# A change to a kernel

A Trainium2 kernel in Tile for eight cores. Each change is traced through the code before it is run; then its result is given, and at the end why.

## The inputs

From the reference program:

~~~python
kernel_name = 'mk_cond_resid_d4_seqx_r4_3834bb'
~~~

The reference program's inputs, by name, type and shape, before any split over the cores:

~~~text
x: bfloat16 [32, 256, 256]
cond_1024: bfloat16 [32, 256]
L0_cond_Wx: bfloat16 [256, 256]
L0_cond_Wh: bfloat16 [256, 256]
L1_cond_W: bfloat16 [256, 256]
L1_cond_V: bfloat16 [256, 256]
L1_cond_alpha: bfloat16 [256]
L2_cond_W_router: bfloat16 [8, 512]
L2_cond_router_bias: bfloat16 [8]
L2_cond_s_w1: bfloat16 [2, 512, 256]
L2_cond_s_w3: bfloat16 [2, 512, 256]
L2_cond_s_w2: bfloat16 [2, 256, 512]
L2_cond_r_w1: bfloat16 [8, 256, 256]
L2_cond_r_w2: bfloat16 [8, 256, 256]
L3_cond_conv_b: bfloat16 [256]
L3_cond_Wp: bfloat16 [256, 128]
L3_cond_bp: bfloat16 [128]
L3_cond_Ws: bfloat16 [256, 64]
L3_cond_bs: bfloat16 [64]
L3_cond_A_log: bfloat16 [64]
L3_cond_dt_log: bfloat16 [64]
L3_cond_Wo: bfloat16 [64, 256]
L3_cond_bo: bfloat16 [256]
~~~

## The kernel

This version passes the check below. Parts that the changes do not touch are left out, as marked.

~~~python
import math
import numpy as np
import concourse.bass as bass
from concourse import mybir
from concourse.masks import make_identity
BF = mybir.dt.bfloat16
F32 = mybir.dt.float32
U32 = mybir.dt.uint32
OP = mybir.AluOpType
ACT = mybir.ActivationFunctionType
PSUM = bass.MemoryType.PSUM
ET = mybir.EngineType
T = 256
NB = 4
GEN = 128
NC = 16
CL = T // NC
WARM = 8
NJ = CL + WARM + 1
CHUNKS = [24] + [32] * 6 + [24, 16]
PE_NS, DVE_NS, ACT_NS, POOL_NS = 420.0, 270.0, 480.0, 520.0
ALPHA_LO = float(np.float32(np.exp(-1.0 / 5.0)))
ALPHA_HI = float(np.float32(np.exp(-1.0 / 25.0)))
def input_shard_spec():
    return {"x": (("core_a", "core_b", "hbm"), None, None)}
def kernel(tc, ins, outs):
# ... lines 27 to 29 left out
    with (
        tc.tile_pool(name="const", bufs=1) as const,
        tc.tile_pool(name="stage", bufs=2) as stage,
        tc.tile_pool(name="work", bufs=3) as work,
        tc.tile_pool(name="psl1", bufs=1, space=PSUM) as psl1,
        tc.tile_pool(name="psw", bufs=5, space=PSUM) as psw,
        tc.tile_pool(name="psa", bufs=1, space=PSUM) as psa,
        tc.manual_schedule(engines={ET.PE, ET.DVE, ET.Activation, ET.Pool}),
    ):
        MM = nc.tensor.matmul
        def mm(o, l, r, start):
            MM(o, lhsT=l, rhs=r, start=start, stop=True, skip_group_check=True)
        warm = const.tile([1, 8], F32, name="warm")
        nc.gpsimd.memset(warm[:], 0.0)
        nc.scalar.activation(out=warm[:], in_=warm[:], func=ACT.Tanh)
        ident = const.tile([128, 128], BF, name="ident")
        make_identity(nc, ident[:])
        cpx = const.tile([128, 128], BF, name="ones")
        nc.vector.memset(cpx[:], 1.0)
        negone = const.tile([1, 128], BF, name="negone")
        nc.vector.memset(negone[:], -1.0)
        onerow = const.tile([1, 512], BF, name="onerow")
        nc.vector.memset(onerow[:], 1.0)
        def load_nat(eng, name, ap, shape):
            t = const.tile(shape, BF, name=name)
            eng.dma_start(out=t[:], in_=ap)
            return t
        Wx_n = load_nat(nc.sync, "Wx_n", ins["L0_cond_Wx"].rearrange("(k p) m -> p k m", p=128), [128, 2, 256])
        Wh_n = load_nat(nc.scalar, "Wh_n", ins["L0_cond_Wh"].rearrange("(k p) m -> p k m", p=128), [128, 2, 256])
        xtok = const.tile([128, 2, NB, 256], BF, name="xtok")
# ... lines 60 to 62 left out
        cown = const.tile([NB, 256], BF, name="cown")
# ... lines 64 to 66 left out
        alp = const.tile([128, 2], BF, name="alp")
        nc.scalar.dma_start(out=alp[:], in_=ins["L1_cond_alpha"].rearrange("(k p) -> p k", p=128))
        P = [psl1.tile([128, GEN // 2, 2, NB], F32, name=f"P{i}") for i in range(2)]
        def l1_init():
            for p in range(2):
                mm(P[p][:].rearrange("p a b c -> p (a b c)"), negone[:], onerow[:], True)
        l1_init()
        def tpose(srcs, dst, np_=128, nf=128):
            n = len(srcs)
            ps = psw.tile([128, 8, 128], BF, name="tp", tag="w")
            for i, s in enumerate(srcs):
                nc.tensor.transpose(ps[:nf, i, :np_], s, ident[:np_, :np_])
            h = n // 2
            nc.scalar.copy(out=dst[:, :h], in_=ps[:nf, :h, :np_])
            nc.vector.tensor_copy(out=dst[:, h:], in_=ps[:nf, h:n, :np_])
        WxT = const.tile([128, 2, 256], BF, name="WxT")
        WhT = const.tile([128, 2, 256], BF, name="WhT")
        WT = const.tile([128, 2, 256], BF, name="WT")
        xT = const.tile([128, 2, T + WARM, NB], BF, name="xT")
        nc.gpsimd.memset(xT[:, :, T:], 0.0)
        HH = const.tile([128, 2, NJ, NC, NB], BF, name="HH")
        nc.gpsimd.memset(HH[:, :, 0], 0.0)
        S = const.tile([128, 2, T + 1, NB], BF, name="S")
        def tr_sq(src, dst):
            tpose([src[:, m, k * 128:(k + 1) * 128] for k in range(2) for m in range(2)],
                  dst[:].rearrange("p k (m c) -> p (k m) c", m=2))
# ... lines 93 to 96 left out
        condT = const.tile([128, 2, NB], BF, name="condT")
# ... lines 98 to 105 left out
        a2 = const.tile([128, 2], F32, name="a2")
        nc.vector.tensor_scalar(out=a2[:], in0=alp[:], scalar1=ALPHA_LO, scalar2=ALPHA_HI, op0=OP.max, op1=OP.min)
        om = const.tile([128, 2], F32, name="om")
        nc.vector.tensor_scalar(out=om[:], in0=a2[:], scalar1=-1.0, scalar2=1.0, op0=OP.mult, op1=OP.add)
        c2 = const.tile([128, 2], F32, name="c2")
        nc.vector.reciprocal(out=c2[:], in_=om[:])
        nc.vector.tensor_tensor(out=c2[:], in0=c2[:], in1=a2[:], op=OP.mult)
        chi = const.tile([128, 2], BF, name="chi")
        nc.vector.tensor_copy(out=chi[:], in_=c2[:])
        nchi = const.tile([128, 2], F32, name="nchi")
        nc.vector.tensor_scalar(out=nchi[:], in0=chi[:], scalar1=-1.0, scalar2=None, op0=OP.mult)
        A = const.tile([128, 2, NB], F32, name="A")
        n0 = const.tile([128, 2, NB], F32, name="n0")
        offd = const.tile([128, 128], BF, name="offd")
        nc.vector.tensor_scalar(out=offd[:], in0=ident[:], scalar1=-1.0, scalar2=1.0, op0=OP.mult, op1=OP.add)
        for m in range(2):
# ... lines 122 to 125 left out
            nc.vector.tensor_tensor(out=blk, in0=blk, in1=offd[:], op=OP.mult)
            nc.vector.scalar_tensor_tensor(out=blk, in0=ident[:], scalar=nchi[:, m:m + 1], in1=blk, op0=OP.mult, op1=OP.add)
        class Op:
            __slots__ = ("eng", "cost", "fn", "deps", "step", "acq", "rel", "after")
            def __init__(self, eng, cost, fn, deps, acq, rel, after):
                self.eng, self.cost, self.fn = eng, cost, fn
                self.deps, self.acq, self.rel, self.after = deps, acq, rel, after
                self.step = None
        LAG = {"pe": 2, "dve": 2, "act": 1, "pool": 1}
        queue = []
        free = {"w": 3, "acc": 1}
        debt = {"pe": 0.0, "dve": 0.0, "act": 0.0, "pool": 0.0}
        def add(eng, cost, fn, deps=(), acq=None, rel=None, after=0, front=False):
            op = Op(eng, cost, fn, [d for d in deps if d is not None], acq, rel, after)
            queue.insert(0 if front else len(queue), op)
            return op
        def ready(op, step):
            if step < op.after:
                return False
            for d in op.deps:
                if d.step is None:
                    return False
                if d.eng == op.eng:
                    lag = 1 if op.eng == "dve" else 0
                else:
                    lag = LAG[op.eng]
                if step < d.step + lag:
                    return False
            return op.acq is None or free[op.acq] > 0
        def fill(step, budget):
            for e in debt:
                debt[e] = min(0.0, debt[e]) + budget[e]
            progress = True
            while progress:
                progress = False
                keep = []
                for op in queue:
                    if debt[op.eng] > 0 and ready(op, step):
                        if op.acq:
                            free[op.acq] -= 1
                        op.fn()
                        op.step = step
                        debt[op.eng] -= op.cost
                        if op.rel:
                            free[op.rel] += 1
                        progress = True
                    else:
                        keep.append(op)
                queue[:] = keep
        def hsl(t):
            if t < NJ - 1:
                return t, 0
            c = (t - WARM) // CL
            return t - CL * c, c
        def h_runs(t0, n):
            runs = []
            for t in range(t0, t0 + n):
                j, c = hsl(t)
                if runs and runs[-1][2] == c and runs[-1][1] + runs[-1][3] == j:
                    runs[-1][3] += 1
                else:
                    runs.append([t, j, c, 1])
            return runs
        def l0_step(j):
            ps = psw.tile([128, 2, NC, NB], F32, name="l0ps", tag="w")
            first = True
            for m in range(2):
                for k in range(2):
                    mm(ps[:, m], WxT[:, k, m * 128:(m + 1) * 128], xT[:, k, j:j + CL * (NC - 1) + 1:CL, :], first)
                    first = False
            for m in range(2):
                for k in range(2):
                    mm(ps[:, m], WhT[:, k, m * 128:(m + 1) * 128], HH[:, k, j], False)
            nc.scalar.activation(out=HH[:, :, j + 1], in_=ps[:], func=ACT.Tanh)
        nbuf = [n0]
        def l1_fill(t0, n, src):
            if src == "x":
                parts = [(t0, n)]
            else:
                parts = []
                t = t0
                while t < t0 + n:
                    e = min(t0 + n, NJ - 1) if t < NJ - 1 else min(t0 + n, ((t - WARM) // CL + 1) * CL + WARM)
                    while hsl(t)[0] == WARM and hsl(t)[1] and e + CL <= t0 + n:
                        e += CL
                    parts.append((t, e - t))
                    t = e
            for (ts, cnt) in parts:
                j, c = hsl(ts)
                for p in range(2):
                    i0 = ((ts % GEN) + p) // 2
                    for k in range(2):
                        if src == "x":
                            r = xT[:, k, ts + p:ts + cnt:2, :]
                        elif cnt > CL and ts >= NJ - 1:
                            r = HH[:, k, WARM + p:WARM + CL:2, c:c + cnt // CL, :].rearrange("p j c b -> p c j b")
                        else:
                            r = HH[:, k, j + p:j + cnt:2, c, :]
                        for m in range(2):
                            mm(P[p][:, i0:i0 + cnt // 2, m, :], WT[:, k, m * 128:(m + 1) * 128], r, False)
        def l1_step(t):
            Pt = P[t % 2][:, (t % GEN) // 2]
            for i in range(4):
                m, k = i // 2, i % 2
                mm(Pt[:, m], V_n[:, k, m * 128:(m + 1) * 128], S[:, k, t], False)
            no = nbuf[0]
            nc.vector.tensor_tensor(out=S[:, :, t + 1, :], in0=Pt, in1=no[:], op=OP.is_gt)
            if t + 1 < T:
                d = work.tile([128, 2, NB], F32, name="l1d")
                nc.vector.tensor_tensor(out=d[:], in0=no[:], in1=Pt, op=OP.subtract)
                nn = work.tile([128, 2, NB], F32, name="l1n")
                nc.vector.tensor_tensor(out=nn[:], in0=d[:], in1=A[:], op=OP.mult)
                nbuf[0] = nn
        w = {}
        deps = {}
        def q_tpose(srcs, dst, np_=128, nf=128, out_dt=BF):
            n = len(srcs)
            box = {}
            def first():
                box["ps"] = psw.tile([128, 8, 128], BF, name="tp", tag="w")
            op = None
            for i, s in enumerate(srcs):
                def go(i=i, s=s):
                    if i == 0:
                        first()
                    nc.tensor.transpose(box["ps"][:nf, i, :np_], s, ident[:np_, :np_])
                op = add("pe", 107, go, [op], acq="w" if i == 0 else None)
            h = n // 2
            e1 = add("act", 160 + 0.83 * h * np_, lambda: nc.scalar.copy(out=dst[:, :h], in_=box["ps"][:nf, :h, :np_]), [op])
            return add("dve", 66 + 1.04 * (n - h) * np_, lambda: nc.vector.tensor_copy(out=dst[:, h:], in_=box["ps"][:nf, h:n, :np_]), [op, e1], rel="w")
        def setup_dma():
            w["s1"] = load_nat(nc.sync, "s1", ins["L2_cond_s_w1"].rearrange("e (g p) d -> p (e g) d", p=128), [128, 8, 256])
            w["call"] = load_nat(nc.sync, "call", ins["cond_1024"][:, :], [32, 256])
            w["Wp"] = load_nat(nc.sync, "Wp", ins["L3_cond_Wp"].rearrange("(k p) n -> p k n", p=128), [128, 2, 128])
            w["s3"] = load_nat(nc.sync, "s3", ins["L2_cond_s_w3"].rearrange("e (g p) d -> p (e g) d", p=128), [128, 8, 256])
            w["wr"] = load_nat(nc.sync, "wr", ins["L2_cond_W_router"][:, :], [8, 512])
            w["cb"] = load_nat(nc.sync, "cb", ins["L3_cond_conv_b"].rearrange("(k p) -> p k", p=128), [128, 2])
            w["bp"] = load_nat(nc.sync, "bp", ins["L3_cond_bp"].rearrange("(p o) -> p o", o=1), [128, 1])
            w["r1"] = load_nat(nc.sync, "r1", ins["L2_cond_r_w1"].rearrange("e (g p) d -> p (e g) d", p=128), [128, 16, 256])
            rb = const.tile([128, 8], BF, name="rb")
            nc.sync.dma_start(out=rb[:], in_=ins["L2_cond_router_bias"].rearrange("(o e) -> o e", o=1).to_broadcast([128, 8]))
            w["rbn"] = rb
            io = nc.inline_tensor(np.broadcast_to(np.arange(8, dtype=np.float32), (128, 8)).copy())
            iota = const.tile([128, 8], F32, name="iota")
            nc.sync.dma_start(out=iota[:], in_=io[:])
            w["iota"] = iota
            Wo = const.tile([65, 256], BF, name="Wo")
            nc.sync.dma_start(out=Wo[0:64], in_=ins["L3_cond_Wo"][:, :])
            nc.sync.dma_start(out=Wo[64:65], in_=ins["L3_cond_bo"].rearrange("(o d) -> o d", o=1))
            w["Wo"] = Wo
            w["bs"] = load_nat(nc.sync, "bs", ins["L3_cond_bs"].rearrange("(p o) -> p o", o=1), [64, 1])
            w["al"] = load_nat(nc.sync, "al", ins["L3_cond_A_log"].rearrange("(p o) -> p o", o=1), [64, 1])
            w["dl"] = load_nat(nc.sync, "dl", ins["L3_cond_dt_log"].rearrange("(p o) -> p o", o=1), [64, 1])
            w["Ws"] = load_nat(nc.sync, "Ws", ins["L3_cond_Ws"].rearrange("(k p) n -> p k n", p=128), [128, 2, 64])
            w["s2"] = load_nat(nc.sync, "s2", ins["L2_cond_s_w2"].rearrange("e (g p) f -> p (e g) f", p=128), [128, 4, 512])
            w["r2"] = load_nat(nc.sync, "r2", ins["L2_cond_r_w2"].rearrange("e (g p) f -> p (e g) f", p=128), [128, 16, 256])
        def setup_l2():
            s1T = const.tile([128, 2, 8, 128], BF, name="s1T")
            s3T = const.tile([128, 2, 8, 128], BF, name="s3T")
            s2T = const.tile([128, 2, 4, 2, 128], BF, name="s2T")
            r1T = const.tile([128, 2, 16, 128], BF, name="r1T")
            r2T = const.tile([128, 8, 2, 2, 128], BF, name="r2T")
            wrT = const.tile([128, 4, 8], BF, name="wrT")
            w.update(s1T=s1T, s3T=s3T, s2T=s2T, r1T=r1T, r2T=r2T, wrT=wrT)
            def grp(src, dst, k, ng):
                o = None
                for g in range(0, ng, 4):
                    o = q_tpose([src[:, g + i, k * 128:(k + 1) * 128] for i in range(4)], dst[:, k, g:g + 4])
                return o
# ... lines 295 to 302 left out
            condR = const.tile([128, 2, 32, NB], BF, name="condR")
            rbf = const.tile([128, 8], F32, name="rbf")
            be = const.tile([128, 8], F32, name="be")
# ... lines 306 to 310 left out
        def setup_l3():
            cT = const.tile([128, 2, 32], F32, name="cT")
            M = const.tile([128, 32, 2, 128], BF, name="M")
            pb = const.tile([128, 1], F32, name="pb")
            dt = const.tile([64, 1], F32, name="dt")
            spA = const.tile([64, 1], F32, name="spA")
            dec = const.tile([64, 1], F32, name="dec")
            dbs = const.tile([64, 1], F32, name="dbs")
            decT = const.tile([64, NB, 32], F32, name="decT")
            decS = {n: const.tile([64, NB, n], F32, name=f"decT{n}") for n in sorted(set(CHUNKS)) if n != 32}
            x3f = const.tile([128, 2, (31 + T) * NB], BF, name="x3f")
            st0 = const.tile([64, NB, 1], F32, name="st0")
# ... lines 323 to 332 left out
            def pbm():
                box["ps"] = psw.tile([128, 512], F32, name="pbp", tag="w")
                for kt in range(2):
                    mm(box["ps"][:, 0:1], w["Wp"][:, kt], w["cb"][:, kt:kt + 1], kt == 0)
            o = add("pe", 60, pbm, acq="w", after=12)
            o1 = add("dve", 80, lambda: nc.vector.tensor_tensor(out=pb[:], in0=box["ps"][:, 0:1], in1=w["bp"][:], op=OP.add), [o], rel="w")
            def sp():
                nc.scalar.activation(out=dt[:], in_=w["dl"][:], func=ACT.Softplus)
                nc.scalar.activation(out=spA[:], in_=w["al"][:], func=ACT.Softplus)
            o2 = add("act", 2900, sp, after=NJ)
            def d1():
                nc.gpsimd.tensor_tensor(out=dec[:], in0=spA[:], in1=dt[:], op=OP.mult)
                nc.gpsimd.tensor_scalar(out=dec[:], in0=dec[:], scalar1=-1.0, scalar2=1.0, op0=OP.mult, op1=OP.add)
                nc.gpsimd.tensor_tensor(out=dbs[:], in0=dt[:], in1=w["bs"][:], op=OP.mult)
                nc.gpsimd.tensor_scalar(out=decT[:].rearrange("p b t -> p (b t)"), in0=cpx[:64, :128], scalar1=dec[:], scalar2=None, op0=OP.mult)
                nc.gpsimd.memset(decT[:, :, 0:1], 0.0)
                for n, d in decS.items():
                    nc.gpsimd.tensor_copy(out=d[:], in_=decT[:, :, 0:n])
            o3 = add("pool", 1500, d1, [o2])
            deps["l3c"] = [o1, o2, o3]
        l2_done = [None, None, None]
        l3_done = [None, None, None]
        def l2(t0, n, after):
            N = n * NB
# ... lines 357 to 359 left out
            x1 = work.tile([128, 2, n, NB], BF, name="x1")
            x2 = work.tile([128, 2, N], BF, name="x2")
# ... lines 362 to 370 left out
            def out_mm(m, lhs, rhs):
                if state["first"]:
                    box["acc"] = psa.tile([128, 2, N], F32, name="acc")
                mm(box["acc"][:, m], lhs, rhs, state["first"])
                state["first"] = False
            def up(wT, base, key, wd):
                prev = None
                for f in range(4):
                    for k in range(2):
                        def go(f=f, k=k):
                            if f == 0 and k == 0:
                                box[key] = psw.tile([128, 4, N], F32, name="hA", tag="w")
                            mm(box[key][:, f], wT[:, k, base + f], x2[:, k], f == 0 and k == 0)
                        prev = add("pe", c_w, go, ox + wd + [prev], acq="w" if f == 0 and k == 0 else None)
                return prev
            def rt():
                box["lg"] = psw.tile([128, 512], F32, name="lg", tag="w")
                for k in range(2):
                    mm(box["lg"][:N, 0:8], x2[:, k], w["wrT"][:, k], k == 0)
                for k in range(2):
                    mm(box["lg"][:N, 0:8], w["condR"][:, k, 0:n].rearrange("p t b -> p (t b)"), w["wrT"][:, 2 + k], False)
            olg = add("pe", 130, rt, ox + [deps["wr"], deps["rb"]], acq="w")
            sm8 = {}
            for nm in ("nx", "ex", "sg", "sel", "m8", "g0", "g1", "sm"):
                sm8[nm] = work.tile([128, 8], F32, name=nm)
            i8 = work.tile([128, 8], U32, name="i8")
            fi = work.tile([128, 2], F32, name="fi")
            one = {nm: work.tile([128, 1], F32, name=nm) for nm in ("den", "ok", "nok", "ri")}
            gt = work.tile([128, 8], BF, name="gt")
            gb = work.tile([128, 8, N], BF, name="gb")
            nx, ex, sg, sel, m8, g0, g1, sm = (sm8[k][:N] for k in ("nx", "ex", "sg", "sel", "m8", "g0", "g1", "sm"))
            den, ok, nok, ri = (one[k][:N] for k in ("den", "ok", "nok", "ri"))
            V = nc.vector
            r = add("dve", 80, lambda: V.tensor_scalar(out=nx, in0=box["lg"][:N, 0:8], scalar1=-1.0, scalar2=None, op0=OP.mult), [olg], rel="w")
            r = add("pool", 1600, lambda: nc.gpsimd.tensor_tensor(out=ex, in0=w["be"][:N], in1=nx, op=OP.pow), [r])
            r = add("dve", 80, lambda: V.tensor_scalar(out=ex, in0=ex, scalar1=1.0, scalar2=None, op0=OP.add), [r])
            r = add("dve", 80, lambda: V.reciprocal(out=sg, in_=ex), [r])
            r = add("dve", 80, lambda: V.tensor_tensor(out=sel, in0=sg, in1=w["rb"][:N], op=OP.add), [r])
# ... lines 409 to 421 left out
            th = [work.tile([128, 4, N], F32, name=f"th{e}") for e in range(2)]
            sl = [work.tile([128, 4, N], BF, name=f"sl{e}") for e in range(2)]
            pr = [work.tile([128, 4, N], BF, name=f"pr{e}") for e in range(2)]
            ge = [work.tile([128, 2, 2, N], BF, name=f"ge{e}") for e in range(4)]
            gg = [work.tile([128, 2, 2, N], BF, name=f"gg{e}") for e in range(4)]
            hb = [work.tile([128, 4, N], BF, name=f"hb{e}") for e in range(2)]
            opr = []
            for e in range(2):
                a = up(w["s1T"], e * 4, ("A", e), deps["s1"])
                a = add("act", 160 + 0.83 * 4 * N, lambda e=e: nc.scalar.activation(out=th[e][:], in_=box[("A", e)][:], func=ACT.Tanh, scale=0.5), [a])
                b = up(w["s3T"], e * 4, ("B", e), deps["s3"])
                last = None
                for f in range(4):
                    last = add("dve", 66 + 1.04 * N, lambda e=e, f=f: V.scalar_tensor_tensor(
                        out=sl[e][:, f], in0=th[e][:, f], scalar=1.0, in1=box[("A", e)][:, f], op0=OP.add, op1=OP.mult), [a], rel="w" if f == 3 else None)
                    if tail:
                        opr.append(add("dve", 66 + 1.04 * N, lambda e=e, f=f: V.scalar_tensor_tensor(
                            out=pr[e][:, f], in0=box[("B", e)][:, f], scalar=0.0625, in1=sl[e][:, f], op0=OP.mult, op1=OP.mult), [b, last], rel="w" if f == 3 else None))
                    else:
                        if f == 0:
                            b = add("act", 160 + 0.83 * 4 * N, lambda e=e: nc.scalar.mul(out=hb[e][:], in_=box[("B", e)][:], mul=0.0625), [b], rel="w")
                        opr.append(add("pool", 130 + 1.7 * N, lambda e=e, f=f: nc.gpsimd.tensor_tensor(
                            out=pr[e][:, f], in0=hb[e][:, f], in1=sl[e][:, f], op=OP.mult), [b, last]))
            oge = []
            for e in range(0, 8, 2):
                a = up(w["r1T"], e * 2, ("R", e), deps["r1"])
                oge.append(add("act", 160 + 0.83 * 4 * N, lambda e=e: nc.scalar.activation(
                    out=ge[e // 2][:].rearrange("p a b n -> p (a b) n"), in_=box[("R", e)][:], func=ACT.Gelu), [a], rel="w"))
            ogb = []
            for q in range(2):
                def bc(q=q):
                    box["gp", q] = psw.tile([128, 4, N], F32, name="gp", tag="w")
                    for e in range(4):
                        mm(box["gp", q][:, e], gt[:N, q * 4 + e:q * 4 + e + 1].to_broadcast([N, 128]), ident[:N, :N], e == 0)
                o = add("pe", 4 * c_w, bc, [ogt], acq="w")
                ogb.append(add("act", 160 + 0.83 * 4 * N, lambda q=q: nc.scalar.copy(out=gb[:, q * 4:q * 4 + 4], in_=box["gp", q][:]), [o], rel="w"))
            ogg = []
# ... lines 459 to 466 left out
            for k in range(2):
                prev = add("pe", c_w, lambda k=k: out_mm(k, ident[:], x2[:, k]), ox + [prev], acq="acc" if k == 0 else None)
            for e in range(2):
                for f in range(4):
                    for m in range(2):
                        prev = add("pe", c_w, lambda e=e, f=f, m=m: out_mm(m, w["s2T"][:, e, f, m], pr[e][:, f]), [opr[e * 4 + f], prev] + deps["s2"])
            for e in range(8):
                for f in range(2):
                    for m in range(2):
                        prev = add("pe", c_w, lambda e=e, f=f, m=m: out_mm(m, w["r2T"][:, e, f, m], gg[e // 2][:, e % 2, f]), [ogg[e], prev] + deps["r2"])
            c0 = (31 + t0) * NB
            l2_done.append(add("act", 160 + 0.83 * 2 * N, lambda: nc.scalar.copy(out=w["x3f"][:, :, c0:c0 + N], in_=box["acc"][:]), [prev], rel="acc"))
            return l2_done[-1]
        l3_prev = [None]
        def l3(t0, n, ox3):
            N = n * NB
            V = nc.vector
# ... lines 484 to 487 left out
            ct = work.tile([64, N], BF, name="ct")
            bt = work.tile([64, N], F32, name="bt")
            us = work.tile([64, N], F32, name="us")
            z = work.tile([64, NB, n], F32, name="z")
            st = work.tile([64, NB, n], F32, name="st", bufs=3)
            y = work.tile([65, n, NB], BF, name="y")
            mine = work.tile([128, 256], BF, name="mine")
            every = work.tile([128, 8, 256], BF, name="every")
            def upm():
                box["up"] = psw.tile([128, 512], F32, name="up", tag="w")
                for kt in range(2):
                    mm(box["up"][:64, :N], w["Ws"][:, kt], x3f[:, kt, c0:c0 + N], kt == 0)
            o = add("pe", 2 * c_w, upm, [ox3], acq="w")
            o3 = l3_done[-3]
            ou = add("act", 160 + 0.83 * N, lambda: nc.scalar.activation(
                out=us[:], in_=box["up"][:64, :N], func=ACT.Identity, bias=w["dbs"][:], scale=w["dt"][:]), [o, o3] + deps["l3c"], rel="w")
            prev = None
            for k in range(32):
                for kt in range(2):
                    def go(k=k, kt=kt):
                        if k == 0 and kt == 0:
                            box["pj"] = psw.tile([128, 512], F32, name="pj", tag="w")
                        mm(box["pj"][:, :N], w["M"][:, k, kt], x3f[:, kt, (t0 + k) * NB:(t0 + k) * NB + N], k == 0 and kt == 0)
                    prev = add("pe", c_w, go, [ox3 if k > 31 - n else l2_done[-2], prev] + deps["M"], acq="w" if k == 0 and kt == 0 else None)
            def acts():
                nc.scalar.activation(out=ct[:], in_=box["pj"][64:128, :N], func=ACT.Tanh, bias=w["pb"][64:128])
                nc.scalar.activation(out=bt[:], in_=box["pj"][0:64, :N], func=ACT.Softplus, bias=w["pb"][0:64])
            oa = add("act", 320 + 1.67 * N + 2600, acts, [prev, o3] + deps["l3c"], rel="w")
            oz = add("dve", 66 + 1.04 * N, lambda: V.tensor_tensor(
                out=z[:], in0=bt[:].rearrange("p (t b) -> p b t", b=NB), in1=us[:].rearrange("p (t b) -> p b t", b=NB), op=OP.mult), [oa, ou])
            pst = w["st"]
            oz = add("dve", 140, lambda: V.scalar_tensor_tensor(
# ... lines 520 to 525 left out
            om = add("pool", 100, lambda: nc.gpsimd.memset(y[64:65], 1.0), [prev])
            oy = add("dve", 66 + 1.04 * N, lambda: V.tensor_tensor(
                out=y[0:64], in0=st[:].rearrange("p b t -> p t b"), in1=ct[:].rearrange("p (t b) -> p t b", b=NB), op=OP.mult), [osc])
            def om1():
                box["op"] = psw.tile([128, 512], F32, name="op", tag="w")
                for kt in range(2):
                    mm(box["op"][:N, kt * 128:(kt + 1) * 128], x3f[:, kt, c0:c0 + N], ident[:], kt == 0)
            oo = add("pe", 2 * c_w, om1, [oa, oy], acq="w")
            oo = add("pe", 150, lambda: mm(box["op"][:N, 0:256], y[:].rearrange("p t b -> p (t b)"), w["Wo"][:], False), [oy, oo, om])
            oe = add("act", 160 + 213, lambda: nc.scalar.copy(out=mine[:N], in_=box["op"][:N, 0:256]), [oo], rel="w")
            def send():
                with tc.collective(replica_groups=[list(range(8))], shared_outs=[every[:N]], sems=1) as cc:
                    (recv,) = cc.sems
                    cc.remote_dma_broadcast_einops(every[:N], mine[:N], remote_sem=recv, repeat="R p f -> S p R f")
                    cc.wait_inc(recv, 16, acquire=[every[:N]])
                for rr in range(8):
                    nc.sync.dma_start(out=out[rr * NB:(rr + 1) * NB, t0:t0 + n, :].rearrange("b t d -> t b d"), in_=every[:N, rr])
# ... lines 543 to 547 left out
        t0 = 0
# ... lines 549 to 551 left out
        LEAD = 3
        fills = {t: 2 for t in range(0, NJ - 1, 2)}
        fills.update({NJ - 1: 40, 64: 64, 128: 64, 192: 64})
        xfills = {0: 8, 8: 56, 64: 64, 128: 64, 192: 64}
        ci = 0
        j = 0
        step = 0
        budget = dict(pe=PE_NS, dve=DVE_NS, act=ACT_NS, pool=POOL_NS)
        budget0 = dict(pe=270.0, dve=330.0, act=400.0, pool=POOL_NS)
        for t in range(-LEAD, T):
            if j < NJ - 1:
                l0_step(j)
                j += 1
                if j == NJ - 1:
                    free["w"] += 2
            if t >= 0:
                if t and t % GEN == 0:
                    l1_init()
                if t in xfills:
                    l1_fill(t, xfills[t], "x")
                if t in fills:
                    l1_fill(t, fills[t], "h")
                l1_step(t)
                while ci < len(bounds) and bounds[ci][0] + bounds[ci][1] <= t + 12:
# ... lines 576 to 579 left out
            fill(t, budget0 if j < NJ - 1 else budget)
        t = T
        big = dict(pe=700.0, dve=700.0, act=700.0, pool=700.0)
        while queue:
            fill(t, big)
            t += 1
            assert t < 3 * T, [(q.eng, q.cost, q.after, [d.step for d in q.deps], q.acq) for q in queue[:4]]
~~~

## The check

Each version is built for the chip and then run in the instruction-level simulator with its race detector on. The run must end, and the outputs must be finite and agree with the reference within bounds. A version can fail by a data race, a semaphore race, a deadlock, NaN or inf, wrong values, a read of memory that it has not written, or a refusal by the build. The simulator fills memory that was never written with NaN and refuses most reads of bytes that still belong to an earlier tile. Tile gives a tile its slot at its first write; tiles of one tag take their slots in the order in which the code first writes them, while other ready work may be reordered; a deadlock over slots is found when the kernel is built. The race detector takes semaphore waits and drains, with what follows from them, as order. Queue order serves between TensorE's matmuls and transposes, except in the row-tile case below; on another engine it does not order a compute instruction's write after an earlier compute instruction's read, whatever the distance. It also counts as data races, when nothing orders them, two engines on one PSUM bank and 32-partition quadrant, reads included; two matmuls from different row tiles of one tiling mode into one bank and quadrant; and two Pool instructions in which different Q7 cores both read or both write the same 16 partitions, the cores being counted from each operand's start partition. A wait on an engine's compute instruction covers its earlier compute instructions. Most reads of SBUF or PSUM bytes last written under another tensor's name are refused, padding included.

## Change 1, to the kernel above

~~~diff
--- before.py
+++ after.py
@@ -18,7 +18,6 @@
 WARM = 8
 NJ = CL + WARM + 1
 CHUNKS = [24] + [32] * 6 + [24, 16]
-PE_NS, DVE_NS, ACT_NS, POOL_NS = 420.0, 270.0, 480.0, 520.0
 ALPHA_LO = float(np.float32(np.exp(-1.0 / 5.0)))
 ALPHA_HI = float(np.float32(np.exp(-1.0 / 25.0)))
 def input_shard_spec():
@@ -32,7 +31,7 @@
         tc.tile_pool(name="stage", bufs=2) as stage,
         tc.tile_pool(name="work", bufs=3) as work,
         tc.tile_pool(name="psl1", bufs=1, space=PSUM) as psl1,
-        tc.tile_pool(name="psw", bufs=5, space=PSUM) as psw,
+        tc.tile_pool(name="psw", bufs=1, space=PSUM) as psw,
         tc.tile_pool(name="psa", bufs=1, space=PSUM) as psa,
         tc.manual_schedule(engines={ET.PE, ET.DVE, ET.Activation, ET.Pool}),
     ):
@@ -71,9 +70,17 @@
             for p in range(2):
                 mm(P[p][:].rearrange("p a b c -> p (a b c)"), negone[:], onerow[:], True)
         l1_init()
+        banks = [psw.tile([128, 512], F32, name=f"bank{i}") for i in range(5)]
+        bank_free = [0.0] * 5
+        def grab(until):
+            i = min(range(5), key=lambda q: bank_free[q])
+            bank_free[i] = until
+            return banks[i]
+        lead_n = [-1000.0]
         def tpose(srcs, dst, np_=128, nf=128):
             n = len(srcs)
-            ps = psw.tile([128, 8, 128], BF, name="tp", tag="w")
+            lead_n[0] += 1
+            ps = grab(lead_n[0])[:].bitcast(BF).rearrange("p (a n) -> p a n", n=128)
             for i, s in enumerate(srcs):
                 nc.tensor.transpose(ps[:nf, i, :np_], s, ident[:np_, :np_])
             h = n // 2
@@ -126,52 +133,70 @@
             nc.vector.tensor_tensor(out=blk, in0=blk, in1=offd[:], op=OP.mult)
             nc.vector.scalar_tensor_tensor(out=blk, in0=ident[:], scalar=nchi[:, m:m + 1], in1=blk, op0=OP.mult, op1=OP.add)
         class Op:
-            __slots__ = ("eng", "cost", "fn", "deps", "step", "acq", "rel", "after")
+            __slots__ = ("eng", "cost", "fn", "deps", "end", "acq", "rel", "after", "bank")
             def __init__(self, eng, cost, fn, deps, acq, rel, after):
                 self.eng, self.cost, self.fn = eng, cost, fn
                 self.deps, self.acq, self.rel, self.after = deps, acq, rel, after
-                self.step = None
-        LAG = {"pe": 2, "dve": 2, "act": 1, "pool": 1}
+                self.end = None
+                self.bank = None
+        LAT = {"pe": 250.0, "dve": 170.0, "act": 210.0, "pool": 210.0}
+        BUSY = 1e9
         queue = []
-        free = {"w": 3, "acc": 1}
-        debt = {"pe": 0.0, "dve": 0.0, "act": 0.0, "pool": 0.0}
-        def add(eng, cost, fn, deps=(), acq=None, rel=None, after=0, front=False):
+        clock = {"pe": 0.0, "dve": 0.0, "act": 0.0, "pool": 0.0}
+        acc_free = [0.0]
+        cur = [None]
+        def bank():
+            return banks[cur[0].bank]
+        def add(eng, cost, fn, deps=(), acq=None, rel=None, after=-1000, front=False):
             op = Op(eng, cost, fn, [d for d in deps if d is not None], acq, rel, after)
             queue.insert(0 if front else len(queue), op)
             return op
-        def ready(op, step):
+        def start_of(op, step):
             if step < op.after:
-                return False
+                return None
+            t = clock[op.eng]
             for d in op.deps:
-                if d.step is None:
-                    return False
-                if d.eng == op.eng:
-                    lag = 1 if op.eng == "dve" else 0
+                if d.end is None:
+                    return None
+                t = max(t, d.end + (LAT[d.eng] if d.eng != op.eng else (60.0 if op.eng != "pe" else 0.0)))
+            if op.acq == "w":
+                t = max(t, min(bank_free))
+            elif op.acq == "acc":
+                t = max(t, acc_free[0])
+            return t if t < BUSY else None
+        def issue(op, t):
+            queue.remove(op)
+            if op.acq == "w":
+                op.bank = min(range(5), key=lambda q: bank_free[q])
+                bank_free[op.bank] = BUSY
+            elif op.acq == "acc":
+                acc_free[0] = BUSY
+            cur[0] = op
+            op.fn()
+            op.end = t + op.cost
+            clock[op.eng] = op.end
+            if op.rel is not None:
+                if op.rel.acq == "w":
+                    bank_free[op.rel.bank] = op.end + LAT[op.eng]
                 else:
-                    lag = LAG[op.eng]
-                if step < d.step + lag:
-                    return False
-            return op.acq is None or free[op.acq] > 0
-        def fill(step, budget):
-            for e in debt:
-                debt[e] = min(0.0, debt[e]) + budget[e]
-            progress = True
-            while progress:
-                progress = False
-                keep = []
+                    acc_free[0] = op.end + LAT[op.eng]
+        def fill(step, limit):
+            while True:
+                best, bt = None, BUSY
+                seen = set()
                 for op in queue:
-                    if debt[op.eng] > 0 and ready(op, step):
-                        if op.acq:
-                            free[op.acq] -= 1
-                        op.fn()
-                        op.step = step
-                        debt[op.eng] -= op.cost
-                        if op.rel:
-                            free[op.rel] += 1
-                        progress = True
-                    else:
-                        keep.append(op)
-                queue[:] = keep
+                    if op.eng in seen:
+                        continue
+                    t = start_of(op, step)
+                    if t is None or t + (op.cost if op.eng in ("pe", "dve") else 0.0) > limit[op.eng]:
+                        continue
+                    if t < bt:
+                        best, bt = op, t
+                    if t <= clock[op.eng]:
+                        seen.add(op.eng)
+                if best is None:
+                    return
+                issue(best, bt)
         def hsl(t):
             if t < NJ - 1:
                 return t, 0
@@ -187,7 +212,7 @@
                     runs.append([t, j, c, 1])
             return runs
         def l0_step(j):
-            ps = psw.tile([128, 2, NC, NB], F32, name="l0ps", tag="w")
+            ps = grab(clock["pe"] + 900.0)[:, 0:2 * NC * NB].rearrange("p (m c b) -> p m c b", m=2, c=NC)
             first = True
             for m in range(2):
                 for k in range(2):
@@ -198,7 +223,7 @@
                     mm(ps[:, m], WhT[:, k, m * 128:(m + 1) * 128], HH[:, k, j], False)
             nc.scalar.activation(out=HH[:, :, j + 1], in_=ps[:], func=ACT.Tanh)
         nbuf = [n0]
-        def l1_fill(t0, n, src):
+        def l1_fill(t0, n, src, par=(0, 1)):
             if src == "x":
                 parts = [(t0, n)]
             else:
@@ -212,7 +237,7 @@
                     t = e
             for (ts, cnt) in parts:
                 j, c = hsl(ts)
-                for p in range(2):
+                for p in par:
                     i0 = ((ts % GEN) + p) // 2
                     for k in range(2):
                         if src == "x":
@@ -241,18 +266,17 @@
         def q_tpose(srcs, dst, np_=128, nf=128, out_dt=BF):
             n = len(srcs)
             box = {}
-            def first():
-                box["ps"] = psw.tile([128, 8, 128], BF, name="tp", tag="w")
-            op = None
+            op = acq = None
             for i, s in enumerate(srcs):
                 def go(i=i, s=s):
                     if i == 0:
-                        first()
+                        box["ps"] = bank()[:].bitcast(BF).rearrange("p (a n) -> p a n", n=128)
                     nc.tensor.transpose(box["ps"][:nf, i, :np_], s, ident[:np_, :np_])
-                op = add("pe", 107, go, [op], acq="w" if i == 0 else None)
+                op = add("pe", 80, go, [op], acq="w" if i == 0 else None)
+                acq = acq or op
             h = n // 2
             e1 = add("act", 160 + 0.83 * h * np_, lambda: nc.scalar.copy(out=dst[:, :h], in_=box["ps"][:nf, :h, :np_]), [op])
-            return add("dve", 66 + 1.04 * (n - h) * np_, lambda: nc.vector.tensor_copy(out=dst[:, h:], in_=box["ps"][:nf, h:n, :np_]), [op, e1], rel="w")
+            return add("dve", 66 + 1.04 * (n - h) * np_, lambda: nc.vector.tensor_copy(out=dst[:, h:], in_=box["ps"][:nf, h:n, :np_]), [op, e1], rel=acq)
         def setup_dma():
             w["s1"] = load_nat(nc.sync, "s1", ins["L2_cond_s_w1"].rearrange("e (g p) d -> p (e g) d", p=128), [128, 8, 256])
             w["call"] = load_nat(nc.sync, "call", ins["cond_1024"][:, :], [32, 256])
@@ -331,11 +355,11 @@
             deps["M"] = ms
             box = {}
             def pbm():
-                box["ps"] = psw.tile([128, 512], F32, name="pbp", tag="w")
+                box["ps"] = bank()
                 for kt in range(2):
                     mm(box["ps"][:, 0:1], w["Wp"][:, kt], w["cb"][:, kt:kt + 1], kt == 0)
             o = add("pe", 60, pbm, acq="w", after=12)
-            o1 = add("dve", 80, lambda: nc.vector.tensor_tensor(out=pb[:], in0=box["ps"][:, 0:1], in1=w["bp"][:], op=OP.add), [o], rel="w")
+            o1 = add("dve", 80, lambda: nc.vector.tensor_tensor(out=pb[:], in0=box["ps"][:, 0:1], in1=w["bp"][:], op=OP.add), [o], rel=o)
             def sp():
                 nc.scalar.activation(out=dt[:], in_=w["dl"][:], func=ACT.Softplus)
                 nc.scalar.activation(out=spA[:], in_=w["al"][:], func=ACT.Softplus)
@@ -374,17 +398,18 @@
                 mm(box["acc"][:, m], lhs, rhs, state["first"])
                 state["first"] = False
             def up(wT, base, key, wd):
-                prev = None
+                prev = acq = None
                 for f in range(4):
                     for k in range(2):
                         def go(f=f, k=k):
                             if f == 0 and k == 0:
-                                box[key] = psw.tile([128, 4, N], F32, name="hA", tag="w")
+                                box[key] = bank()[:, 0:4 * N].rearrange("p (a n) -> p a n", a=4)
                             mm(box[key][:, f], wT[:, k, base + f], x2[:, k], f == 0 and k == 0)
                         prev = add("pe", c_w, go, ox + wd + [prev], acq="w" if f == 0 and k == 0 else None)
-                return prev
+                        acq = acq or prev
+                return prev, acq
             def rt():
-                box["lg"] = psw.tile([128, 512], F32, name="lg", tag="w")
+                box["lg"] = bank()
                 for k in range(2):
                     mm(box["lg"][:N, 0:8], x2[:, k], w["wrT"][:, k], k == 0)
                 for k in range(2):
@@ -401,7 +426,7 @@
             nx, ex, sg, sel, m8, g0, g1, sm = (sm8[k][:N] for k in ("nx", "ex", "sg", "sel", "m8", "g0", "g1", "sm"))
             den, ok, nok, ri = (one[k][:N] for k in ("den", "ok", "nok", "ri"))
             V = nc.vector
-            r = add("dve", 80, lambda: V.tensor_scalar(out=nx, in0=box["lg"][:N, 0:8], scalar1=-1.0, scalar2=None, op0=OP.mult), [olg], rel="w")
+            r = add("dve", 80, lambda: V.tensor_scalar(out=nx, in0=box["lg"][:N, 0:8], scalar1=-1.0, scalar2=None, op0=OP.mult), [olg], rel=olg)
             r = add("pool", 1600, lambda: nc.gpsimd.tensor_tensor(out=ex, in0=w["be"][:N], in1=nx, op=OP.pow), [r])
             r = add("dve", 80, lambda: V.tensor_scalar(out=ex, in0=ex, scalar1=1.0, scalar2=None, op0=OP.add), [r])
             r = add("dve", 80, lambda: V.reciprocal(out=sg, in_=ex), [r])
@@ -427,34 +452,34 @@
             hb = [work.tile([128, 4, N], BF, name=f"hb{e}") for e in range(2)]
             opr = []
             for e in range(2):
-                a = up(w["s1T"], e * 4, ("A", e), deps["s1"])
+                a, qa = up(w["s1T"], e * 4, ("A", e), deps["s1"])
                 a = add("act", 160 + 0.83 * 4 * N, lambda e=e: nc.scalar.activation(out=th[e][:], in_=box[("A", e)][:], func=ACT.Tanh, scale=0.5), [a])
-                b = up(w["s3T"], e * 4, ("B", e), deps["s3"])
+                b, qb = up(w["s3T"], e * 4, ("B", e), deps["s3"])
                 last = None
                 for f in range(4):
                     last = add("dve", 66 + 1.04 * N, lambda e=e, f=f: V.scalar_tensor_tensor(
-                        out=sl[e][:, f], in0=th[e][:, f], scalar=1.0, in1=box[("A", e)][:, f], op0=OP.add, op1=OP.mult), [a], rel="w" if f == 3 else None)
+                        out=sl[e][:, f], in0=th[e][:, f], scalar=1.0, in1=box[("A", e)][:, f], op0=OP.add, op1=OP.mult), [a], rel=qa if f == 3 else None)
                     if tail:
                         opr.append(add("dve", 66 + 1.04 * N, lambda e=e, f=f: V.scalar_tensor_tensor(
-                            out=pr[e][:, f], in0=box[("B", e)][:, f], scalar=0.0625, in1=sl[e][:, f], op0=OP.mult, op1=OP.mult), [b, last], rel="w" if f == 3 else None))
+                            out=pr[e][:, f], in0=box[("B", e)][:, f], scalar=0.0625, in1=sl[e][:, f], op0=OP.mult, op1=OP.mult), [b, last], rel=qb if f == 3 else None))
                     else:
                         if f == 0:
-                            b = add("act", 160 + 0.83 * 4 * N, lambda e=e: nc.scalar.mul(out=hb[e][:], in_=box[("B", e)][:], mul=0.0625), [b], rel="w")
+                            b = add("act", 160 + 0.83 * 4 * N, lambda e=e: nc.scalar.mul(out=hb[e][:], in_=box[("B", e)][:], mul=0.0625), [b], rel=qb)
                         opr.append(add("pool", 130 + 1.7 * N, lambda e=e, f=f: nc.gpsimd.tensor_tensor(
                             out=pr[e][:, f], in0=hb[e][:, f], in1=sl[e][:, f], op=OP.mult), [b, last]))
             oge = []
             for e in range(0, 8, 2):
-                a = up(w["r1T"], e * 2, ("R", e), deps["r1"])
+                a, qa = up(w["r1T"], e * 2, ("R", e), deps["r1"])
                 oge.append(add("act", 160 + 0.83 * 4 * N, lambda e=e: nc.scalar.activation(
-                    out=ge[e // 2][:].rearrange("p a b n -> p (a b) n"), in_=box[("R", e)][:], func=ACT.Gelu), [a], rel="w"))
+                    out=ge[e // 2][:].rearrange("p a b n -> p (a b) n"), in_=box[("R", e)][:], func=ACT.Gelu), [a], rel=qa))
             ogb = []
             for q in range(2):
                 def bc(q=q):
-                    box["gp", q] = psw.tile([128, 4, N], F32, name="gp", tag="w")
+                    box["gp", q] = bank()[:, 0:4 * N].rearrange("p (a n) -> p a n", a=4)
                     for e in range(4):
                         mm(box["gp", q][:, e], gt[:N, q * 4 + e:q * 4 + e + 1].to_broadcast([N, 128]), ident[:N, :N], e == 0)
                 o = add("pe", 4 * c_w, bc, [ogt], acq="w")
-                ogb.append(add("act", 160 + 0.83 * 4 * N, lambda q=q: nc.scalar.copy(out=gb[:, q * 4:q * 4 + 4], in_=box["gp", q][:]), [o], rel="w"))
+                ogb.append(add("act", 160 + 0.83 * 4 * N, lambda q=q: nc.scalar.copy(out=gb[:, q * 4:q * 4 + 4], in_=box["gp", q][:]), [o], rel=o))
             ogg = []
             for e in range(8):
                 if tail and e % 2:
@@ -466,6 +491,8 @@
             prev = None
             for k in range(2):
                 prev = add("pe", c_w, lambda k=k: out_mm(k, ident[:], x2[:, k]), ox + [prev], acq="acc" if k == 0 else None)
+                if k == 0:
+                    qacc = prev
             for e in range(2):
                 for f in range(4):
                     for m in range(2):
@@ -475,7 +502,7 @@
                     for m in range(2):
                         prev = add("pe", c_w, lambda e=e, f=f, m=m: out_mm(m, w["r2T"][:, e, f, m], gg[e // 2][:, e % 2, f]), [ogg[e], prev] + deps["r2"])
             c0 = (31 + t0) * NB
-            l2_done.append(add("act", 160 + 0.83 * 2 * N, lambda: nc.scalar.copy(out=w["x3f"][:, :, c0:c0 + N], in_=box["acc"][:]), [prev], rel="acc"))
+            l2_done.append(add("act", 160 + 0.83 * 2 * N, lambda: nc.scalar.copy(out=w["x3f"][:, :, c0:c0 + N], in_=box["acc"][:]), [prev], rel=qacc))
             return l2_done[-1]
         l3_prev = [None]
         def l3(t0, n, ox3):
@@ -494,25 +521,27 @@
             mine = work.tile([128, 256], BF, name="mine")
             every = work.tile([128, 8, 256], BF, name="every")
             def upm():
-                box["up"] = psw.tile([128, 512], F32, name="up", tag="w")
+                box["up"] = bank()
                 for kt in range(2):
                     mm(box["up"][:64, :N], w["Ws"][:, kt], x3f[:, kt, c0:c0 + N], kt == 0)
             o = add("pe", 2 * c_w, upm, [ox3], acq="w")
             o3 = l3_done[-3]
             ou = add("act", 160 + 0.83 * N, lambda: nc.scalar.activation(
-                out=us[:], in_=box["up"][:64, :N], func=ACT.Identity, bias=w["dbs"][:], scale=w["dt"][:]), [o, o3] + deps["l3c"], rel="w")
+                out=us[:], in_=box["up"][:64, :N], func=ACT.Identity, bias=w["dbs"][:], scale=w["dt"][:]), [o, o3] + deps["l3c"], rel=o)
             prev = None
             for k in range(32):
                 for kt in range(2):
                     def go(k=k, kt=kt):
                         if k == 0 and kt == 0:
-                            box["pj"] = psw.tile([128, 512], F32, name="pj", tag="w")
+                            box["pj"] = bank()
                         mm(box["pj"][:, :N], w["M"][:, k, kt], x3f[:, kt, (t0 + k) * NB:(t0 + k) * NB + N], k == 0 and kt == 0)
                     prev = add("pe", c_w, go, [ox3 if k > 31 - n else l2_done[-2], prev] + deps["M"], acq="w" if k == 0 and kt == 0 else None)
+                    if k == 0 and kt == 0:
+                        qpj = prev
             def acts():
                 nc.scalar.activation(out=ct[:], in_=box["pj"][64:128, :N], func=ACT.Tanh, bias=w["pb"][64:128])
                 nc.scalar.activation(out=bt[:], in_=box["pj"][0:64, :N], func=ACT.Softplus, bias=w["pb"][0:64])
-            oa = add("act", 320 + 1.67 * N + 2600, acts, [prev, o3] + deps["l3c"], rel="w")
+            oa = add("act", 320 + 1.67 * N + 2600, acts, [prev, o3] + deps["l3c"], rel=qpj)
             oz = add("dve", 66 + 1.04 * N, lambda: V.tensor_tensor(
                 out=z[:], in0=bt[:].rearrange("p (t b) -> p b t", b=NB), in1=us[:].rearrange("p (t b) -> p b t", b=NB), op=OP.mult), [oa, ou])
             pst = w["st"]
@@ -523,16 +552,16 @@
                 data1=z[:].rearrange("p b t -> p (b t)"), initial=0.0, op0=OP.mult, op1=OP.add), [oz])
             l3_prev[0] = osc
             w["st"] = st[:, :, n - 1]
-            om = add("pool", 100, lambda: nc.gpsimd.memset(y[64:65], 1.0), [prev])
+            om = add("pool", 100, lambda: nc.gpsimd.memset(y[64:65], 1.0), [prev, o3])
             oy = add("dve", 66 + 1.04 * N, lambda: V.tensor_tensor(
                 out=y[0:64], in0=st[:].rearrange("p b t -> p t b"), in1=ct[:].rearrange("p (t b) -> p t b", b=NB), op=OP.mult), [osc])
             def om1():
-                box["op"] = psw.tile([128, 512], F32, name="op", tag="w")
+                box["op"] = bank()
                 for kt in range(2):
                     mm(box["op"][:N, kt * 128:(kt + 1) * 128], x3f[:, kt, c0:c0 + N], ident[:], kt == 0)
-            oo = add("pe", 2 * c_w, om1, [oa, oy], acq="w")
+            oo = qop = add("pe", 2 * c_w, om1, [oa, oy], acq="w")
             oo = add("pe", 150, lambda: mm(box["op"][:N, 0:256], y[:].rearrange("p t b -> p (t b)"), w["Wo"][:], False), [oy, oo, om])
-            oe = add("act", 160 + 213, lambda: nc.scalar.copy(out=mine[:N], in_=box["op"][:N, 0:256]), [oo], rel="w")
+            oe = add("act", 160 + 213, lambda: nc.scalar.copy(out=mine[:N], in_=box["op"][:N, 0:256]), [oo], rel=qop)
             def send():
                 with tc.collective(replica_groups=[list(range(8))], shared_outs=[every[:N]], sems=1) as cc:
                     (recv,) = cc.sems
@@ -550,37 +579,58 @@
             bounds.append((t0, n))
             t0 += n
         LEAD = 3
-        fills = {t: 2 for t in range(0, NJ - 1, 2)}
-        fills.update({NJ - 1: 40, 64: 64, 128: 64, 192: 64})
-        xfills = {0: 8, 8: 56, 64: 64, 128: 64, 192: 64}
+        STEP = 566.0
+        def block_fill(t0, n, src, deps_):
+            for p in (1, 0):
+                add("pe", 4 * (0.52 * max(2 * n, 52)), lambda p=p: l1_fill(t0, n, src, (p,)), deps_, front=True)
+        def reset(h):
+            for p in (1, 0):
+                ops.append(add("dve", 340, lambda p=p: nc.vector.memset(P[p][:, h * GEN // 4:(h + 1) * GEN // 4], -1.0), front=True))
         ci = 0
         j = 0
-        step = 0
-        budget = dict(pe=PE_NS, dve=DVE_NS, act=ACT_NS, pool=POOL_NS)
-        budget0 = dict(pe=270.0, dve=330.0, act=400.0, pool=POOL_NS)
+        C = 0.0
         for t in range(-LEAD, T):
             if j < NJ - 1:
                 l0_step(j)
+                clock["pe"] = max(clock["pe"], C) + 8 * 36.0
+                clock["act"] = max(clock["act"], clock["pe"] + 200.0) + 160.0
                 j += 1
-                if j == NJ - 1:
-                    free["w"] += 2
             if t >= 0:
-                if t and t % GEN == 0:
-                    l1_init()
-                if t in xfills:
-                    l1_fill(t, xfills[t], "x")
-                if t in fills:
-                    l1_fill(t, fills[t], "h")
+                if t == 0:
+                    l1_fill(0, 8, "x")
+                elif t == 2:
+                    block_fill(8, 16, "x", [])
+                elif t == 4:
+                    block_fill(24, 40, "x", [])
+                elif t == 8:
+                    block_fill(64, 64, "x", [])
+                if t < NJ - 1 and t % 2 == 0:
+                    l1_fill(t, 2, "h")
+                    clock["pe"] = max(clock["pe"], C) + 216.0
+                elif t == NJ - 1:
+                    l1_fill(t, 8, "h")
+                    clock["pe"] = max(clock["pe"], C) + 216.0
+                    block_fill(64, 64, "h", [])
+                    block_fill(32, 32, "h", [])
+                elif t == 66 or t == 130:
+                    h = (t // 64) - 1
+                    ops = []
+                    reset(h)
+                    block_fill(t - 2 + 64, 64, "h", ops)
+                    block_fill(t - 2 + 64, 64, "x", ops)
                 l1_step(t)
+                clock["pe"] = max(clock["pe"], C) + 81.0
+                clock["dve"] = max(clock["dve"], clock["pe"] + 257.0) + 77.0
+                C = clock["dve"] + 150.0
+                clock["dve"] += 160.0
                 while ci < len(bounds) and bounds[ci][0] + bounds[ci][1] <= t + 12:
                     c = bounds[ci]
                     ox3 = l2(c[0], c[1], c[0] + c[1] + 1)
                     l3(c[0], c[1], ox3)
                     ci += 1
-            fill(t, budget0 if j < NJ - 1 else budget)
-        t = T
-        big = dict(pe=700.0, dve=700.0, act=700.0, pool=700.0)
-        while queue:
-            fill(t, big)
-            t += 1
-            assert t < 3 * T, [(q.eng, q.cost, q.after, [d.step for d in q.deps], q.acq) for q in queue[:4]]
+            else:
+                C += 700.0
+            lim = C + (25.0 if t >= NJ else 120.0)
+            fill(t, {"pe": lim, "dve": lim + 330.0, "act": lim, "pool": lim})
+        fill(T + 1, {e: BUSY for e in clock})
+        assert not queue, [(q.eng, q.cost, q.after, [d.end for d in q.deps], q.acq) for q in queue[:4]]
~~~

### Trace

1. The diff, hunk by hunk.
 - `PE_NS...` constants and the budget dicts go. `psw` becomes `bufs=1`.
 - Five tiles `bank0..bank4` [128,512] F32 replace all tiles of tag "w". `grab(until)` picks the bank with the least `bank_free`. `tpose` uses a bitcast view.
 - `Op`, `add`, `start_of`, `issue` and `fill` become a time model. A bank is BUSY from its `acq` op to its `rel` op.
 - `l0_step` uses `grab`. `l1_fill` gains `par`.
 - `q_tpose`, `pbm`, `up`, `rt`, `bc`, `upm`, `go`, `om1` take `bank()`, with `rel=` naming the acquiring op. `acc` does likewise.
 - `om` gains `o3`.
 - The main loop re-times the fills. `reset` (a VectorE memset of -1.0 on half of P) replaces the second `l1_init`.

2. PSUM space. Each `P` tile is 64·2·4·4 = 2048 bytes, so two banks. Five `bank{i}` and one `acc` follow: 2+5+1 = 8 of 8. Do five tiles in a comprehension share one slot under `bufs=1`? `P` in `psl1` uses the same idiom with `bufs=1` and needs both tiles alive, so explicit names separate the tags. It fits.

3. Views. 512 F32 bitcast to BF is 1024 = 8·128. `bank()[:, 0:4*N]` at N=128 is 512 columns. The l0 view has 2·16·4 = 128 columns. Transposes and matmuls write under the same tile name as the readers, so no other tensor's bytes are read. Every fp32 group opens with a start matmul (`first`, `kt == 0`, `f == 0 and k == 0`, `e == 0`), which clears the bits over the bank for the quadrants written, so leftovers of the former user are overwritten.

4. Memset seeding of P. Question: are later `start=False` matmuls added to -1.0, or do they overwrite it? The Trainium skill's PSUM page says VectorE writes neither set nor clear the bits, and warns that only a zero seed is safe either way. Here `l1_init` wrote all 512 columns on 128 partitions with start, setting every bit, and nothing later uses start or a transpose in these two banks. The bits stay set, so -1.0 is accumulated onto. F32 from VectorE to PSUM is legal.

5. Halves. At t=66, h = 66//64-1 = 0, columns 0:32 (times 0..63 and 128..191); fills start at 128. At t=130, h = 1, columns 32:64; fills start at 192. Steps 63 and 127 were traced earlier, so no live value is lost. The fills sit ahead of the memsets in the queue, but `deps_` is `ops`, holding both memsets at that point, and `start_of` returns None until they are issued.

6. Are the fills traced before their step? At t=66 VectorE starts at C+10, limit C+25+330: 10+340 = 350 ≤ 355, one memset per step. Each PE fill costs 266 in a window of 257+77+150+25 = 509. All are out in a handful of steps, well before 128. At t=2, two ops of 108 cover 8..23; at t=4, two of 166 cover 24..63; at t=8, two of 266 cover 64..127. The h part for 24..31 is immediate; 32..63 (133 each) and 64..127 are queued at t=24. The last `l0_step` is at t=20, so HH is complete by then.

7. Indices. (24,8): `hsl` gives j=8, c=1, rows 8..15. (32,32) splits into (32,8), (40,16), (56,8). (64,64) splits into (64,8), (72,48) with c=4:7, then (120,8). Output counts `cnt // 2` match. Each time receives x once: 8, 16, 40, 64, 64, 64 sum to 256.

8. `grab` ignores BUSY: can all five be BUSY at an `l0_step`? The old `free["w"] = 3` kept two back; that reserve is gone. Taking the queue as mostly `q_tpose` groups g1, g2, ...:
 - t=-3: pe 288, lim 820; g1 and half of g2.
 - t=-2: g2 ends, g3 begins; three BUSY.
 - t=-1: g4; g1's VectorE copy runs 1998 to 2330, freeing its bank at 2500; three remain BUSY.
 - t=0: pe 2729, lim 3333. g5 takes g1's bank, g6 takes the l0 bank at 3049. g2's copy runs 3223 to 3555 and frees a bank at 3725, past lim. Four BUSY, one for the next grab.
 - t=1: grab takes it; g3 is copied; three BUSY.

9. Middle trip of the same. From t=1 each step issues one VectorE copy starting at C+10 and ending near C+342. Its bank frees 170 later, beyond lim = C+120, so the queue cannot take it in that step. At t=6 g11 and g12 are acquired and g8's bank is released: four BUSY again, one left. The grab at t=7 finds it. Traced order is exclusive there, since the copy was already traced. `setup_l2` and `setup_l3` are partly left out, so the exact mix is unknown; nothing printed drives it to five. `l2` ops come with after=25, once l0 is finished.

10. Ordering on a reused bank. The slot release between users is gone. Is PE's next write still ordered after the ACT and VectorE reads? All users address one tile, and dependencies on a tile are kept by bank between engines, even for disjoint columns such as `pbm` writing column 0. So each new matmul waits for the last readers. Row starts are all 0, giving no row-tile pair.

11. Early release. Bank A is released at f=3 of `sl`; f=0..3 share the same deps and cost, and `t < bt` is strict, so queue order holds and f=3 is last. In the tail, `pr` f=3 waits for the latest `last`. `q_tpose` releases on the VectorE copy, which depends on `e1`. `acc` is released by the copy to x3f. `qpj`, `qop` and `qacc` name the acquiring op. No reader follows its release.

12. Starvation. `pj` may hold a bank awaiting `ox3`, but its start needs `l2_done[-2]`, so one chunk does so at a time; four banks serve l2, whose holders release on their own evictions. `up` and `oa` wait for the chunk three back, older in the queue. The final `fill` has no time limit. Work tiles with three slots keep the `o3` guards, and `om` gains one, so y's fourth first write follows the earlier chunk. No cycle appears.

13. Weighing. No certain fault emerged. The riskiest access is `grab` in `l0_step`, closed by one release per step landing past `lim`; next is the -1.0 memset, closed by the whole-bank `l1_init`. The forecast is a pass, with residual doubt over unseen setup ops occupying VectorE.

Verdict before the run: it passes the check (chance of passing: 75 in 100).

### Result

The version passed the check.

## Why change 1 passed

A near version deadlocked:

~~~text
concourse.bass_interp.DeadlockException: Deadlock detected!
Tile y_3306 (needed by I-4524, InstMemset from kernel.py::555) is waiting for a slot of tag 'y' (without tag= or offset=, a tile's tag is its name) of pool 'work' (bufs=3); all of that tag's slots are held by y_1563, y_2164, y_2696.
If the tiles on a line above must be live at the same time, raise bufs= for their tag or give some of them another tag.
Core 0, ins I-4644, InstTensorTensor from kernel.py::489 deadlocked waiting for instruction I-4524, InstMemset from kernel.py::555 to start in instruction I-4644
[cut]
~~~

From that version to this one:

~~~diff
--- before.py
+++ after.py
@@ -553,5 +553,5 @@
             l3_prev[0] = osc
             w["st"] = st[:, :, n - 1]
-            om = add("pool", 100, lambda: nc.gpsimd.memset(y[64:65], 1.0), [prev])
+            om = add("pool", 100, lambda: nc.gpsimd.memset(y[64:65], 1.0), [prev, o3])
             oy = add("dve", 66 + 1.04 * N, lambda: V.tensor_tensor(
                 out=y[0:64], in0=st[:].rearrange("p b t -> p t b"), in1=ct[:].rearrange("p (t b) -> p t b", b=NB), op=OP.mult), [osc])
~~~

The tightest place is the pool tag `y` in `work` (`bufs=3`). In the message a chunk's first write of `y` is the Pool memset `om` (line 555), and Tile hands out the slot there. The fourth chunk's memset must wait until an earlier chunk has finished with its `y`.

In the near version `om` depended on `[prev]` alone, the last `pj` matmul. The new time model could therefore put it in the Pool queue before work that the release of a held slot still waited for. The message shows `y_3306`, needed by a Pool `InstMemset`, waiting while `y_1563`, `y_2164`, `y_2696` hold every slot, and an `InstTensorTensor` on core 0 stuck waiting for that memset to start. Line 489 falls in the unprinted body of the `ogg` loop in `l2`. A holder's own `l2` was traced before the first write of its `y`, since in the time model `om` comes after `prev` and `prev` after `ox3`, so that instruction, which stands behind the memset in the Pool stream, belongs to a later chunk. Likely a matmul that needs its result stands in the TensorE queue ahead of a holder's last read of `y`; the message cut leaves the cycle unproven.

Here `[prev, o3]` makes `start_of` return None until `o3 = l3_done[-3]` has an `end`, so the memset is written into the Pool stream after the op that the chunk three back left in `l3_done`, presumably its last; the lines that append it are not printed. `ou` and `oa` already carried `o3`. In the kernel before, `om` also had only `[prev]`; there the step-and-budget `fill` happened to issue it late enough.

The rule comes from the check's text and the message: a slot is taken at first write.

On a chip. No chip run of this version is shown, and a pass in the simulator leaves that open.

The trace in hindsight. The forecast was right. Step 12 decided it: it named the three-slot work tiles, `o3`, and that `om` gains it. It is thin, with no trace of which Pool work would stand behind an early memset. One clause of it is false: that the start of `pj` needs `l2_done[-2]` holds only for the last two chunks, of 24 and 16. With n = 32, `k > 31 - n` is true from k = 0, so the start needs `ox3` itself and `pj` holds no bank while it waits for that; the conclusion stands.

Step 2 is true, if tersely put: each `P` tile is 64·2·4·4 = 2048 bytes, one bank, its "so two banks" counts the pair, and the sum 2+5+1 = 8 stands.

Steps 8 and 9 rested on guessed queue contents, since `setup_l2` and `setup_l3` are partly left out. The pass settles that no `grab` broke the run, and that the -1.0 memset seed gave right values in the simulator.

To carry over. When a change lets a scheduler issue ops earlier in an order pinned by `manual_schedule`, check for each rotating tile that the op making its first write, even a small memset of one row, is not put ahead of work that the release of the slot it needs still waits for.
